# A change to a kernel

A Trainium2 kernel in raw Bass for eight cores. Each change is traced through the code before it is run; then its result is given, and at the end why.

## The inputs

From the reference program:

~~~python
kernel_name = 'mk_prb_d1_jaxref_1024_c22093'
def setup_inputs(seed: int = 0):
    np.random.seed(seed)
    _w = jnp.asarray
    def _L0_attn_setup():
        import jax, jax.numpy as jnp
        import numpy as np
        BSZ, T, DM, N = (8, 4096, 1024, 64)
        LN_EPS = 1e-05
        key = jax.random.key(seed)
        ks = jax.random.split(key, 7)
        return {'x': jax.random.normal(ks[0], (BSZ, T, DM), jnp.float32), 'log_A': jax.random.normal(ks[1], (DM, N), jnp.float32) * 0.01 - 4.0, 'B_param': jax.random.normal(ks[2], (DM, N), jnp.float32) * 0.01, 'C_param': jax.random.normal(ks[3], (DM, N), jnp.float32) * 0.01, 'D_param': jnp.ones((DM,), jnp.float32), 'log_dt': jax.random.normal(ks[4], (DM,), jnp.float32) * 0.01 - 4.0, 'ln_gamma': jnp.ones((DM,), jnp.float32), 'ln_beta': jnp.zeros((DM,), jnp.float32), 'W_out': jax.random.normal(ks[5], (DM, DM), jnp.float32) / np.sqrt(DM).astype(np.float32), 'b_out': jnp.zeros((DM,), jnp.float32)}
    _L0_attn_in = _L0_attn_setup()
    def _L0_ffn_setup():
        import jax, jax.numpy as jnp
        import numpy as np
        EMB = 1024
        FF = 4 * EMB
        def _ternary(w):
            scale = jnp.maximum(jnp.mean(jnp.abs(w)), 1e-08)
            w_t = jnp.clip(jnp.round(w / scale), -1.0, 1.0)
            return w + jax.lax.stop_gradient(w_t - w)
        key = jax.random.key(seed)
        kx, k1, k2, kb1, kb2 = jax.random.split(key, 5)
        x = jax.random.normal(kx, (4, 2048, EMB), dtype=jnp.float32)
        lim1 = 1.0 / np.sqrt(EMB)
        lim2 = 1.0 / np.sqrt(FF)
        W1 = jax.random.uniform(k1, (FF, EMB), jnp.float32, -lim1, lim1)
        b1 = jax.random.uniform(kb1, (FF,), jnp.float32, -lim1, lim1)
        W2 = jax.random.uniform(k2, (EMB, FF), jnp.float32, -lim2, lim2)
        b2 = jax.random.uniform(kb2, (EMB,), jnp.float32, -lim2, lim2)
        return {'x': x, 'W1': W1, 'b1': b1, 'W2': W2, 'b2': b2}
    _L0_ffn_in = _L0_ffn_setup()
    _d = {
        "L0_attn_x": _L0_attn_in["x"],
        "L0_attn_log_A": _L0_attn_in["log_A"],
        "L0_attn_B_param": _L0_attn_in["B_param"],
        "L0_attn_C_param": _L0_attn_in["C_param"],
        "L0_attn_D_param": _L0_attn_in["D_param"],
        "L0_attn_log_dt": _L0_attn_in["log_dt"],
        "L0_attn_ln_gamma": _L0_attn_in["ln_gamma"],
        "L0_attn_ln_beta": _L0_attn_in["ln_beta"],
        "L0_attn_W_out": _L0_attn_in["W_out"],
        "L0_attn_b_out": _L0_attn_in["b_out"],
        "L0_ffn_W1": _L0_ffn_in["W1"],
        "L0_ffn_b1": _L0_ffn_in["b1"],
        "L0_ffn_W2": _L0_ffn_in["W2"],
        "L0_ffn_b2": _L0_ffn_in["b2"],
    }
    _x0 = _d["L0_attn_x"]
    _d["L0_attn_x"] = jax.random.normal(jax.random.fold_in(jax.random.key(seed), 1), (8, 2048, 1024), dtype=_x0.dtype)
    del _x0
    return _d
~~~

## The kernel

This version passes the check below. Parts that the changes do not touch are left out, as marked.

~~~python
import math
import numpy as np
from contextlib import ExitStack
import concourse.bass as bass
import concourse.mybir as mybir
from concourse.bass_utils import run_bass_kernel_spmd
F32 = mybir.dt.float32
BF16 = mybir.dt.bfloat16
FP8 = mybir.dt.float8e4
U8 = mybir.dt.uint8
U32 = mybir.dt.uint32
AF = mybir.ActivationFunctionType
ALU = mybir.AluOpType
AX = mybir.AxisListType
T, D, NS, L, M, FF = 2048, 1024, 64, 128, 16, 4096
NU = 4
KX = 5
NKX = KX + 1
PAIRS = [(k, j) for k in range(NKX) for j in range(k + 1)]
NR = len(PAIRS)
NV = NR + NKX + 1
RW = 64
LAM0 = math.exp(-8.0)
TSn = 2048.0
EPS = 1e-5
NB, BT, NF, NP = 4, 512, 32, 16
ONE8, MINUS8 = 56.0, 184.0
NRES = 7
W1_ORDER = [7, 8, 9, 0, 10, 11, 1, 12, 13, 2, 14, 3, 4, 15, 5, 6]
W1_RANK = {p: i for i, p in enumerate(W1_ORDER)}
STREAM_SLOT = {7: 2, 8: 1, 9: 0, 10: 2, 11: 1, 12: 0, 13: 1, 14: 0, 15: 0}
STREAM_PREV = {10: 7, 11: 8, 12: 9, 13: 11, 14: 12, 15: 14}
STREAM_USE = {p: sum(1 for q in STREAM_SLOT if q < p and STREAM_SLOT[q] == STREAM_SLOT[p])
              for p in STREAM_SLOT}
NMR = 2 * NKX
CW = 256 + (NKX + 1) * NMR
RWID = 3 * 512 + 3 * 128
K_ORDER = [0, 1, NU] + list(range(2, NU))
BC_ORDER = [NU] + list(range(NU))
CUTS = [slice(0, 512), slice(512, 1024)]
LAST_CUTS = [slice(0, 512), slice(512, 768), slice(768, 1024)]
W2_ORDER = list(range(3, NP)) + [0, 1, 2]
def _host_constants():
# ... lines 44 to 62 left out
    rr = np.arange(T, dtype=np.float64)
    for k in range(NKX):
        cWE[NR + k, :] = np.cumsum(np.exp(-LAM0 * rr) * (rr / TSn) ** k / math.factorial(k))
    cWE[NR + NKX, :] = 1.0
    c["cQ"] = cQ.astype(np.float32)
    c["cWE"] = cWE.astype(np.float32)
    cC = np.zeros((128, CW))
    for hf in range(2):
        cC[64 * hf:64 * hf + 64, hf * 128:(hf + 1) * 128] = 1.0
        for k in range(NKX):
            cC[64 * hf:64 * hf + 64, 256 + k * NMR + 2 * k + hf] = 1.0
    cC[0:NMR, 256 + NKX * NMR:] = np.eye(NMR)
    c["cC"] = cC.astype(np.float32)
    c["cID"] = np.eye(128, dtype=np.float32)
    return c
def build_nc():
    nc = bass.Bass("TRN2", target_bir_lowering=False)
    def din(name, shape):
        return nc.dram_tensor(name, shape, F32, kind="ExternalInput")
    x_in = din("x", [T, D])
    abc_in = din("abc", [128, 3 * 512])
    rows_in = din("rows", [2, RWID])
    par_in = din("par", [128, NF + 24])
    wo_in = din("wo", [4, 128, 2048])
    bout = din("bout", [D])
    w1_in = din("w1", [NP, 128, 2048])
    w2_in = din("w2", [NP, 128, 2048])
    b2 = din("b2", [D])
    cP_in = din("cP", [128, (NU + 1) * 128])
    cQ_in = din("cQ", [128, M * NR])
    cWE_in = din("cWE", [NV, M * 128])
    cC_in = din("cC", [128, CW])
    cID_in = din("cID", [128, 128])
    out_t = nc.dram_tensor("out", [T, D], F32, kind="ExternalOutput")
    scr_yw = nc.dram_tensor("scr_yw", [T, D], F32)
    scr_t = nc.dram_tensor("scr_t", [128, 1], F32)
    cur = [16512]
    def place(size):
        at = cur[0]
        cur[0] = at + (size + 31) // 32 * 32
        assert cur[0] <= 229344, cur[0]
        return at
    def at(name, cols, dt, offset):
        return nc.alloc_sbuf_tensor_at(name, [128, cols], dt, offset=offset)
    a_W1Q = place(32768)
    a_W2Q = place(32768)
# ... lines 109 to 140 left out
    S = at("S", 8 * NR, F32, a_H1 + 30720)
# ... lines 142 to 144 left out
    yws = [at(f"yws{i}", D, F32, a_H2 + 16384 + 4096 * i) for i in range(2)]
    PF = at("PF", (NU + 1) * 128, F32, a_H2 + 28672)
    wv = [at("wv0", M * 128, BF16, a_H2 + 24576), at("wv1", M * 128, BF16, a_R)]
    PP = [at(f"PP{i}", (NU + 1) * 128, BF16, a_R + 4096 + 1280 * i) for i in range(2)]
# ... lines 149 to 151 left out
    lB, lC = lBC[:, 0:512], lBC[:, 512:1024]
    dte = at("dte", 512, F32, a_W2Q + 6144)
    lG = at("lG", 512, F32, a_W2Q + 8192)
    mrow = at("mrow", 512, F32, a_W2Q + 10240)
    rD = at("rD", 512, BF16, a_XT + 4096)
    selb = at("selb", 256, BF16, a_XT + 5120)
    wk = [at(f"wk{k}", 512, F32, a_W2Q + 12288 + 2048 * k) for k in range(NKX)]
    wg = [at(f"wg{k}", 512, F32, a_W2Q + 24576 + 2048 * k) for k in range(NU)]
    gh = at("gh", 512, F32, a_XT + 2048)
    rows = at("rows", RWID, F32, a_XT + 6144)
    cC = at("cCs", CW, F32, a_XT + 14336)
    xr = [at(f"xr{i}", D, F32, a_XT + 8192 * i) for i in range(2)]
    yr = [at(f"yr{i}", D, F32, a_XT + 4096 + 8192 * i) for i in range(2)]
    bo_bc = at("bo_bc", D, F32, a_XT + 16384)
# ... lines 166 to 171 left out
    def small(name, cols, dt=F32):
        return at(name, cols, dt, place(cols * (2 if dt == BF16 else 4)))
# ... lines 174 to 194 left out
    nc.const_aps.register(F32, 0.0, cst[:, 0:1])
    nc.const_aps.register(F32, 1.0, cst[:, 1:2])
    pX = nc.alloc_psum_tensor("pX", [128, 1024], F32)
    pQ = nc.alloc_psum_tensor("pQ", [128, 1024], F32)
    pY = nc.alloc_psum_tensor("pY", [128, 1024], F32)
    pW = nc.alloc_psum_tensor("pW", [128, 1024], F32)
    ptile = [pX, pQ, pY, pW]
    pA = [t_[:, hf * 512:(hf + 1) * 512] for t_ in ptile for hf in range(2)]
    xbank = [pX[:, 0:512].bitcast(BF16), pX[:, 512:1024].bitcast(BF16)]
    vbank = pQ[:, 512:1024].bitcast(BF16)
    st = ExitStack()
    def sem(name):
        return st.enter_context(nc.semaphore(name))
    def out_psum(e, n, cs):
        return ptile[0][:, 0:256] if n == 2 else ptile[e % 4][:, cs]
    def bc_row(t, off, n=128, width=D):
        return bass.AP(t, off, [[0, n], [1, width]])
    with st:
        d_rows = sem("d_rows")
        d_cC = sem("d_cC")
        d_lA = sem("d_lA")
# ... lines 216 to 235 left out
        s_cst = sem("s_cst")
        s_zero = sem("s_zero")
        s_row = sem("s_row")
        s_exp = sem("s_exp")
        s_w = sem("s_w")
        s_rD = sem("s_rD")
        s_gh = sem("s_gh")
        s_wg = sem("s_wg")
        s_bc = sem("s_bc")
        s_gm = sem("s_gm")
        s_mrow = sem("s_mrow")
        s_mev = sem("s_mev")
        s_mom = sem("s_mom")
        s_var = sem("s_var")
# ... lines 250 to 254 left out
        s_xTev = sem("s_xTev")
# ... lines 256 to 262 left out
        s_yTev = sem("s_yTev")
        s_wout = sem("s_wout")
        s_yWev = sem("s_yWev")
# ... lines 266 to 276 left out
        with nc.Block() as blk:
            @blk.sync
            def _(sy):
                sy.dma_start(rows[0:2, :], rows_in.ap()).then_inc(d_rows, 16)
                sy.dma_start(lA[:, :], abc_in.ap()[:, 0:512]).then_inc(d_lA, 16)
                sy.dma_start(lBC[:, :], abc_in.ap()[:, 512:1536]).then_inc(d_abc, 16)
                for c in range(4):
                    sy.dma_start(gx[c][:, :],
                                 x_in.ap()[c * 128:(c + 1) * 128, :]).then_inc(d_x[c], 16)
                def load_x(c):
                    sy.wait_ge(s_xn, c - 3)
                    sy.dma_start(gx[c % 4][:, :],
                                 x_in.ap()[c * 128:(c + 1) * 128, :]).then_inc(d_xl[c % 4], 16)
                def load_w1_sum(p):
                    src = w1_in.ap()[p, :, :]
                    if p < 3:
                        sy.dma_start(res1[p][:, :], src).then_inc(d_res1[p], 16)
                    elif p < NRES:
                        if p == 3:
                            sy.wait_ge(s_mom, 1)
                        sy.dma_start(kr[p - 3][:, :], src).then_inc(d_kr[p - 3], 16)
                    else:
                        sl = STREAM_SLOT[p]
                        if p in STREAM_PREV:
                            sy.wait_ge(s_ab1, W1_RANK[STREAM_PREV[p]] + 1)
                        sy.dma_start(rw[sl][:, :], src).then_inc(d_rw[sl], 16)
                load_x(4)
                load_x(5)
# ... lines 305 to 325 left out
                def load_w2_sum(i):
                    if i < 4:
                        sy.wait_ge(s_q1, 3 + i + 1)
                    else:
                        sy.wait_ge(s_ab2, i - 3)
                    sy.dma_start(kr[i % 4][:, :],
                                 w2_in.ap()[W2_ORDER[i], :, :]).then_inc(d_kr[i % 4], 16)
                def load_w2(n):
                    if n == 0:
                        sy.wait_ge(s_mm1, NF)
                    elif n == 1:
                        sy.wait_ge(s_ssm, M)
                    elif n == 2:
                        sy.wait_ge(s_mm1, 2 * NF)
                    else:
                        sy.wait_ge(s_q2, n + 1)
                    sy.dma_start(p2[n % 3][:, :], w2_in.ap()[3 + n, :, :]).then_inc(d_p2[n % 3], 16)
# ... lines 343 to 357 left out
                def load_xy(e):
                    sl = slice(e * 128, (e + 1) * 128)
                    if e >= 2:
                        sy.wait_ge(s_ep, e - 1)
                    else:
                        sy.wait_ge(s_q2, NP)
                    sy.dma_start(xr[e % 2][:, :], x_in.ap()[sl, :]).then_inc(d_xr[e % 2], 16)
                    sy.dma_start(yr[e % 2][:, :], scr_yw.ap()[sl, :]).then_inc(d_yr[e % 2], 16)
# ... lines 366 to 380 left out
            def _(gp):
                gp.memset(wv[0][:, :], 0.0)
                gp.memset(wv[1][:, :], 0.0)
                gp.memset(Va[0][:, :], 0.0)
                gp.memset(Va[1][:, :], 0.0).then_inc(s_zero, 1)
                gp.dma_start(cID[:, :], cID_in.ap()).then_inc(d_cid, 16)
                gp.dma_start(cQ[:, :], cQ_in.ap()).then_inc(d_tab, 16)
                gp.dma_start(PF[:, :], cP_in.ap()).then_inc(d_tab, 16)
                gp.wait_ge(s_zero, 1)
                gp.dma_start(wv[0][0:NV, :], cWE_in.ap()).then_inc(d_we, 16)
                gp.dma_start(wv[1][RW:RW + NV, :], cWE_in.ap()).then_inc(d_we, 16)
                gp.wait_ge(d_x[1], 16)
                for q in range(4):
                    gp.dma_start(woT[:, q * 2048:(q + 1) * 2048],
                                 wo_in.ap()[q, :, :]).then_inc(d_wo[q // 2], 16)
                def store_yw(i):
                    gp.wait_ge(s_yWev, i + 1)
                    gp.dma_start(scr_yw.ap()[i * 128:(i + 1) * 128, :],
                                 yws[i % 2][:, :]).then_inc(d_yw[i % 2], 16)
                for i in range(M):
                    store_yw(i)
            @blk.scalar
            def _(ac):
                ac.dma_start(cC[:, :], cC_in.ap()).then_inc(d_cC, 16)
                ac.dma_start(par[:, :], par_in.ap()).then_inc(d_par, 16)
                ac.wait_ge(s_cst, 1)
                ac.activation(dump[:, 0:1], cst[:, 0:1], AF.Exp)
                ac.wait_ge(d_lA, 16)
                ac.activation(lA[:, :], lA[:, :], AF.Exp).then_inc(s_exp, 1)
                ac.wait_ge(s_row, 1)
                ac.activation(dte[:, :], pY[:, 0:512], AF.Exp).then_inc(s_exp, 1)
                ac.wait_ge(s_row, 2)
                ac.activation(gh[:, :], pQ[:, 0:512], AF.Copy, bias=0.0,
                              scale=1.0).then_inc(s_gh, 1)
                ac.activation(dump[:, 1:2], cst[:, 0:1], AF.Sqrt, bias=cst[:, 2:3])
                mv3 = mv.ap().rearrange("p (c two) -> p c two", two=2)
                def gm_evict(i):
                    k = BC_ORDER[i]
                    ac.wait_ge(s_bc, i + 1)
                    ps = pW if i % 2 == 0 else pY
                    ac.activation(gm[k][:, :], ps[:, :], AF.Copy, bias=0.0,
                                  scale=1.0).then_inc(s_gm, 1)
                def sqrt1(g):
                    ac.wait_ge(s_var, g + 1)
                    ac.activation(sd.ap().unsqueeze(2)[:, 2 * g:2 * g + 2, :],
                                  mv3[:, 2 * g:2 * g + 2, 1:2], AF.Sqrt,
                                  bias=cst[:, 2:3]).then_inc(s_sq1, 1)
                def sqrt2(g):
                    ac.wait_ge(s_rs, g + 1)
                    ac.activation(sd2[:, 2 * g:2 * g + 2], y2[:, 2 * g:2 * g + 2], AF.Sqrt,
                                  bias=cst[:, 2:3]).then_inc(s_sq2, 1)
                def normalise(c):
                    ac.wait_ge(s_rs, c // 2 + 1)
                    if c >= 4:
                        ac.wait_ge(s_Q, c - 3)
                    ac.activation(xn[c % 4][:, :], gx[c % 4][:, :], AF.Identity,
                                  bias=sb[:, c:c + 1],
                                  scale=rstd[:, c:c + 1]).then_inc(s_xn, 1)
                def xT_evict(c):
                    ac.wait_ge(s_T, c + 1)
                    if c == 8:
                        ac.wait_ge(s_ab1, W1_RANK[10] + 1)
                    if c == 12:
                        ac.wait_ge(s_ab1, W1_RANK[13] + 1)
                    ac.activation(xT[:, c * 1024:(c + 1) * 1024], xbank[c % 2],
                                  AF.Copy, bias=0.0, scale=1.0).then_inc(s_xTev, 1)
                def VT_evict(c):
                    ac.wait_ge(s_vtr, c + 1)
                    if c >= 2:
                        ac.wait_ge(s_ssm, c - 1)
                    ac.activation(VTs[c % 2][:, :], vbank[:, 0:512], AF.Copy,
                                  bias=0.0, scale=1.0).then_inc(s_vt, 1)
                def abs1(n):
                    p = W1_ORDER[n]
# ... lines 455 to 469 left out
                def yT_evict(i):
                    ac.wait_ge(s_ssm, i + 1)
                    if i >= 2:
                        ac.wait_ge(s_wout, i - 1)
                    ac.activation(yT[i % 2][:, :], pY[:, :], AF.Copy,
                                  bias=0.0, scale=1.0).then_inc(s_yTev, 1)
                def yW_evict(i):
                    ac.wait_ge(s_wout, i + 1)
                    if i >= 2:
                        ac.wait_ge(d_yw[i % 2], 16 * (i // 2))
                    ac.activation(yws[i % 2][:, :], pW[:, :], AF.Copy,
                                  bias=0.0, scale=1.0).then_inc(s_yWev, 1)
                gm_evict(0)
                gm_evict(1)
                gm_evict(2)
                sqrt1(0)
                gm_evict(3)
                normalise(0)
                gm_evict(4)
                sqrt2(0)
                normalise(1)
                xT_evict(0)
                ac.wait_ge(s_mrow, 1)
                ac.activation(mrow[0:NMR, :], pQ[0:NMR, 512:1024], AF.Copy, bias=0.0,
                              scale=1.0).then_inc(s_mev, 1)
                xT_evict(1)
                sqrt1(1)
                VT_evict(0)
                normalise(2)
                sqrt2(1)
                for c in range(M):
                    yT_evict(c)
                    if c + 2 < M:
                        xT_evict(c + 2)
# ... lines 504 to 518 left out
                def gelu(b, f):
                    n = b * NF + f
                    ac.wait_ge(s_mm1, n + 1)
                    ac.activation(h[b][:, f * BT:(f + 1) * BT], pA[n % 8], AF.Gelu,
                                  bias=b1s[:, f:f + 1]).then_inc(s_gelu, 1)
                def abs2(i):
                    ac.wait_ge(d_kr[i % 4], 16 * (i // 4 + 2))
                    if i < 13:
                        dst = kr[i % 4]
                    else:
                        ac.wait_ge(s_ab2, i)
                        dst = junk
                    ac.activation(dst[:, :], kr[i % 4][:, :], AF.Abs,
                                  accum_out=ab2[:, i:i + 1]).then_inc(s_ab2, 1)
# ... lines 533 to 540 left out
            def _(dv):
# ... lines 542 to 547 left out
                mv3 = mv.ap().rearrange("p (c two) -> p c two", two=2)
                def stats(c):
                    if c < 4:
                        dv.wait_ge(d_x[c], 16)
                    else:
                        dv.wait_ge(d_xl[c % 4], 16 * (c // 4))
                    dv.bn_stats(bns[:, c * 12:c * 12 + 6], gx[c % 4][:, 0:512])
                    dv.bn_stats(bns[:, c * 12 + 6:c * 12 + 12], gx[c % 4][:, 512:1024])
                def aggregate(g):
                    dv.bn_aggr(mv[:, 4 * g:4 * g + 2], bns[:, 24 * g:24 * g + 12])
                    dv.bn_aggr(mv[:, 4 * g + 2:4 * g + 4],
                               bns[:, 24 * g + 12:24 * g + 24]).then_inc(s_var, 1)
                def stats_pair(g):
                    stats(2 * g)
                    stats(2 * g + 1)
                    dv.drain()
                    aggregate(g)
                def finish_pair(g):
                    cs = slice(2 * g, 2 * g + 2)
                    dv.wait_ge(s_sq1, g + 1)
                    dv.reciprocal(rstd[:, cs], sd[:, cs])
                    dv.drain()
                    dv.tensor_tensor(vt1.ap().unsqueeze(2)[:, cs, :], mv3[:, cs, 1:2],
                                     rstd.ap().unsqueeze(2)[:, cs, :], ALU.mult)
                    dv.scalar_tensor_tensor(sb.ap().unsqueeze(2)[:, cs, :], mv3[:, cs, 0:1], -1.0,
                                            rstd.ap().unsqueeze(2)[:, cs, :],
                                            ALU.mult, ALU.mult)
                    dv.drain()
                    dv.tensor_tensor(y2[:, cs], vt1[:, cs], rstd[:, cs],
                                     ALU.mult).then_inc(s_rs, 1)
                    dv.tensor_scalar(sa[:, cs], rstd[:, cs], 1.0, None, ALU.add)
                def finish_pair2(g):
                    cs = slice(2 * g, 2 * g + 2)
                    dv.wait_ge(s_sq2, g + 1)
                    dv.reciprocal(rstd2[:, cs], sd2[:, cs])
                    dv.drain()
                def power(k):
                    dv.tensor_tensor(wk[k][:, :], wk[k - 1][:, :], lG[:, :],
                                     ALU.mult).then_inc(s_w, 1)
                def times_gamma(k):
                    dv.tensor_tensor(wg[k][:, :], wk[k][:, :], gh[:, :],
                                     ALU.mult).then_inc(s_wg, 1)
                dv.wait_ge(d_rows, 16)
                dv.tensor_tensor(rD[0:2, :], rows[0:2, 512:1024], rows[0:2, 1024:1536], ALU.mult)
                dv.tensor_copy(selb[0:2, :], rows[0:2, 1664:1920]).then_inc(s_rD, 1)
                dv.wait_ge(s_exp, 2)
                dv.tensor_tensor(lA[:, :], lA[:, :], dte[:, :], ALU.mult)
                dv.wait_ge(d_abc, 16)
                dv.tensor_tensor(lB, lB, dte[:, :], ALU.mult)
                dv.drain()
                dv.tensor_tensor(wk[0][:, :], lC, lB, ALU.mult).then_inc(s_w, 1)
                dv.tensor_scalar(lG[:, :], lA[:, :], LAM0, -TSn, ALU.subtract, ALU.mult)
                dv.drain()
                dv.wait_ge(s_gh, 1)
                times_gamma(0)
                power(1)
                dv.drain()
                times_gamma(1)
                power(2)
                dv.drain()
                times_gamma(2)
                stats(0)
                stats(1)
                dv.drain()
                aggregate(0)
                power(3)
                dv.drain()
                times_gamma(3)
                power(4)
                dv.drain()
                power(5)
                finish_pair(0)
                v3 = [Va[i].ap().rearrange("p (b r) -> p b r", r=RW) for i in range(2)]
                m3 = mst.ap().rearrange("p (b r) -> p b r", r=NR)
                S3 = S.ap().rearrange("p (b r) -> p b r", r=NR)
                q3 = pQ[:, 0:8 * NR].rearrange("p (b r) -> p b r", r=NR)
                def make_u(c):
                    dv.wait_ge(s_xn, c + 1)
                    if c >= 2:
                        dv.wait_ge(s_ssm, c - 1)
                    for k in K_ORDER:
                        if c == 0:
                            dv.wait_ge(s_gm, BC_ORDER.index(k) + 1)
                        dv.tensor_tensor(u[c % 2][k][:, :], xn[c % 4][:, :], gm[k][:, :], ALU.mult)
                    if c == 0:
                        finish_pair2(0)
                        dv.wait_ge(d_tab, 32)
                    dv.tensor_scalar(cQs[c % 2][:, :], cQ[:, c * NR:(c + 1) * NR],
                                     rstd2[:, c:c + 1], None, ALU.mult)
                    dv.tensor_scalar(PP[c % 2][:, :], PF[:, :], rstd2[:, c:c + 1], None,
                                     ALU.mult).then_inc(s_u, 1)
                def make_V(c):
                    dv.wait_ge(s_Q, c)
                    if c == 1:
                        dv.tensor_copy(S3[:, :, :], q3).then_inc(s_S, 1)
                    else:
                        dv.tensor_tensor(S3[:, :, :], S3[:, :, :], q3, ALU.add).then_inc(s_S, 1)
                    dv.drain()
                    if c >= 2:
                        dv.wait_ge(s_vtr, c - 1)
                    dv.tensor_tensor(v3[c % 2][:, :, 0:NR], S3[:, :, :], m3[:, :, :],
                                     ALU.mult).then_inc(s_vm, 1)
                make_u(0)
                stats(2)
                stats(3)
                dv.drain()
                aggregate(1)
                make_u(1)
                finish_pair(1)
                mom = pQ[:, 0:8 * NKX].rearrange("p (k b) -> p k b", b=8)
                dv.wait_ge(s_mom, 1)
                dv.wait_ge(d_par, 16)
                dv.wait_ge(s_zero, 1)
                for i in range(2):
                    dv.tensor_tensor(
                        v3[i][:, :, NR:NR + NKX],
                        mom.rearrange("p k b -> p b k"),
                        bet8.unsqueeze(2).to_broadcast([128, 8, NKX]), ALU.mult)
                    dv.tensor_tensor(v3[i][:, :, NR + NKX:NR + NKX + 1],
                                     D8.unsqueeze(2), bet8.unsqueeze(2), ALU.mult)
                for k in range(NKX):
                    r0 = k * (k + 1) // 2
                    inst = dv.tensor_tensor(
                        m3[:, :, r0:r0 + k + 1],
                        mom[:, k, :].unsqueeze(2).to_broadcast([128, 8, k + 1]),
                        gam8.unsqueeze(2).to_broadcast([128, 8, k + 1]), ALU.mult)
                inst.then_inc(s_vm, 1)
                finish_pair2(1)
                for c in range(M):
                    if c % 2 == 1 and c // 2 + 2 < 8:
                        finish_pair(c // 2 + 2)
                    if c + 1 < M:
                        make_V(c + 1)
                    if 2 <= c + 1 < M:
# ... lines 682 to 684 left out
                    if c % 2 == 1 and c // 2 + 2 < 8:
                        finish_pair2(c // 2 + 2)
                def set_threshold(src, o):
                    dv.tensor_scalar(thr[:, o:o + 1], src, 1.0 / (FF * D), 1e-8,
                                     ALU.mult, ALU.max)
                    dv.drain()
                    dv.tensor_scalar(thr[:, o + 1:o + 2], thr[:, o:o + 1], 0.5, None, ALU.mult)
                    dv.tensor_scalar(thr[:, o + 2:o + 3], thr[:, o:o + 1], -0.5, None, ALU.mult)
                    dv.drain()
                def quant(src, dst8, dstw, p, o, done):
                    cs = slice(p * 2048, (p + 1) * 2048)
                    ws = slice(p * 512, (p + 1) * 512)
                    dv.tensor_scalar(mb[p % 2][:, :], src[:, :], thr[:, o + 2:o + 3], MINUS8,
                                     ALU.is_lt, ALU.mult)
                    dv.tensor_scalar(dst8[:, cs], src[:, :], thr[:, o + 1:o + 2], ONE8,
                                     ALU.is_gt, ALU.mult)
                    dv.drain()
                    dv.tensor_tensor(dstw[:, ws], dstw[:, ws], mbw[p % 2],
                                     ALU.bitwise_or).then_inc(done, 1)
# ... lines 704 to 734 left out
                for e in range(M):
# ... lines 736 to 746 left out
                    for n, cs in enumerate(LAST_CUTS if e == M - 1 else CUTS):
                        dv.wait_ge(s_mm2, 2 * e + n + 1)
                        inst = dv.tensor_tensor(osb[i][:, cs], out_psum(e, n, cs), xr[i][:, cs],
                                                ALU.add)
                        if e == M - 1 or n == 1:
                            inst.then_inc(s_ep, 1)
            @blk.tensor
            def _(te):
                def bc_pair(ps, src):
                    for hf in range(2):
                        inst = te.matmul(ps[:, hf * 512:(hf + 1) * 512],
                                         cC[:, hf * 128:(hf + 1) * 128], src[:, :],
                                         start=True, stop=True)
                    inst.then_inc(s_bc, 1)
                def transpose_x(c):
                    te.wait_ge(s_xn, c + 1)
                    if c >= 2:
                        te.wait_ge(s_xTev, c - 1)
                    for b in range(8):
                        inst = te.transpose(xbank[c % 2][:, b * 128:(b + 1) * 128],
                                            xn[c % 4][:, b * 128:(b + 1) * 128], cID[:, :])
                    inst.then_inc(s_T, 1)
                def chunk_Q(c):
                    te.wait_ge(s_u, c + 1)
                    if c >= 1:
                        te.wait_ge(s_S, c)
                    for b in range(8):
                        inst = te.matmul(pQ[:, b * NR:(b + 1) * NR],
                                         xn[c % 4][:, b * 128:(b + 1) * 128], cQs[c % 2][:, :],
                                         start=True, stop=True)
                    inst.then_inc(s_Q, 1)
                def transpose_V(c):
                    te.wait_ge(s_vm, c + 1)
                    if c >= 1:
                        te.wait_ge(s_vt, c)
                    for i in range(4):
                        inst = te.transpose(vbank[:, i * 128:(i + 1) * 128],
                                            Va[c % 2][:, i * 128:(i + 1) * 128], cID[:, :])
                    inst.then_inc(s_vtr, 1)
                def ssm_local(c):
                    te.wait_ge(s_u, c + 1)
                    if c >= 1:
                        te.wait_ge(s_yTev, c)
                    for hb in range(2):
                        for k in K_ORDER:
                            for b in range(4 * hb, 4 * hb + 4):
                                bs = slice(b * 128, (b + 1) * 128)
                                te.matmul(pY[:, bs], u[c % 2][k][:, bs],
                                          PP[c % 2][:, k * 128:(k + 1) * 128],
                                          start=(k == 0 and b == 4 * hb), stop=False)
                def ssm_state(c):
                    te.wait_ge(s_vt, c + 1)
                    for b in range(8):
                        inst = te.matmul(pY[:, b * 128:(b + 1) * 128],
                                         VTs[c % 2][:, (b // 2) * 128:(b // 2 + 1) * 128],
                                         wv[b % 2][:, c * 128:(c + 1) * 128],
                                         start=False, stop=(b % 4 == 3))
                    inst.then_inc(s_ssm, 1)
                def wout(i):
                    te.wait_ge(s_yTev, i + 1)
                    if i >= 1:
                        te.wait_ge(s_yWev, i)
                    for hf in range(2):
                        if i == 0:
                            te.wait_ge(d_wo[hf], 32)
                        for b in range(8):
                            q = hf * 4096 + b * 512
                            inst = te.matmul(pW[:, hf * 512:(hf + 1) * 512],
                                             yT[i % 2][:, b * 128:(b + 1) * 128],
                                             woT[:, q:q + 512],
                                             start=(b == 0), stop=(b == 7))
                    inst.then_inc(s_wout, 1)
                te.wait_ge(d_rows, 16)
                for i, dst in enumerate((pY[:, 0:512], pQ[:, 0:512])):
                    te.matmul(dst, rows[0:2, 1536:1664], rows[0:2, i * 512:(i + 1) * 512],
                              start=True, stop=True).then_inc(s_row, 1)
                te.wait_ge(s_rD, 1)
                for hf in range(2):
                    inst = te.matmul(pW[:, hf * 512:(hf + 1) * 512],
                                     selb[0:2, hf * 128:(hf + 1) * 128], rD[0:2, :],
                                     start=True, stop=True)
                inst.then_inc(s_bc, 1)
                def moment(k):
                    te.wait_ge(s_w, k + 1)
                    inst = te.matmul(pQ[0:NMR, 512:1024], cC[:, 256 + k * NMR:256 + (k + 1) * NMR],
                                     wk[k][:, :], start=(k == 0), stop=(k == NKX - 1))
                    if k == NKX - 1:
                        inst.then_inc(s_mrow, 1)
                def moment_columns():
                    te.wait_ge(s_mev, 1)
                    mom = pQ[:, 0:8 * NKX].rearrange("p (k h j) -> p j k h", h=2, j=4)
                    for j in range(4):
                        inst = te.matmul(mom[:, j, :, :], mrow[0:NMR, j * 128:(j + 1) * 128],
                                         cC[0:NMR, 256 + NKX * NMR:CW], start=True, stop=True)
                    inst.then_inc(s_mom, 1)
                te.wait_ge(d_cC, 16)
                moment(0)
                te.wait_ge(s_exp, 2)
                for k in range(NU):
                    te.wait_ge(s_wg, k + 1)
                    if k >= 1:
                        te.wait_ge(s_gm, k)
                    bc_pair(pY if k % 2 == 0 else pW, wg[k])
                te.wait_ge(d_cid, 16)
                transpose_x(0)
                for k in range(1, NKX):
                    moment(k)
                transpose_x(1)
                te.wait_ge(s_gh, 1)
                moment_columns()
                te.wait_ge(s_gm, NU + 1)
                te.wait_ge(d_we, 32)
                for c in range(M):
                    if c >= 1 and c + 1 < M:
                        chunk_Q(c)
                    ssm_local(c)
                    if c == 0:
                        transpose_V(0)
                        chunk_Q(0)
                    ssm_state(c)
                    if c + 2 < M:
                        transpose_x(c + 2)
                    if c + 1 < M:
                        transpose_V(c + 1)
                    if c >= 1:
# ... lines 872 to 874 left out
                te.matmul(pQ[:, 0:1], onesf[:, :], tot[:, 0:1],
                          start=True, stop=True).then_inc(s_sc, 1)
                wout(M - 1)
                def mm1(b, f):
                    n = b * NF + f
                    if b == 0:
                        te.wait_ge(s_q1, f // 2 + 1)
                    if n == 0:
                        te.wait_ge(s_xTev, M)
                    if n == 3:
                        te.wait_ge(s_vt, M)
                    if n == 4:
                        te.wait_ge(s_yTev, M)
                    if n == 6:
                        te.wait_ge(s_yWev, M)
                    if n >= 8:
                        te.wait_ge(s_gelu, n - 7)
                    x3 = xT[:, b * 4096:(b + 1) * 4096].rearrange("p (c k t) -> p k c t", c=4, k=8)
                    for k in range(8):
                        inst = te.matmul(pA[n % 8],
                                         w1q8[:, f * 1024 + k * 128:f * 1024 + (k + 1) * 128],
                                         x3[:, k, :, :], start=(k == 0), stop=(k == 7))
                    inst.then_inc(s_mm1, 1)
                def mm2(b):
                    for tk in range(4):
# ... lines 900 to 905 left out
                        for n, cs in enumerate(cuts):
                            if n == 2:
                                te.wait_ge(s_ep, M - 3)
                            for f in range(NF):
                                if e == 0 and cs.start == 0 and f % 2 == 0:
                                    te.wait_ge(s_q2, f // 2 + 1)
                                inst = te.matmul(
# ... lines 913 to 915 left out
                                    start=(f == 0), stop=(f == NF - 1))
                            inst.then_inc(s_mm2, 1)
                for b in range(NB):
                    for f in range(NF):
# ... lines 920 to 927 left out
    def halves(a):
        return a.reshape(2, 512, NS).transpose(0, 2, 1).reshape(128, 512)
    def cols(a):
        return a.reshape(8, 128).T
# ... lines 932 to 966 left out
~~~

## The check

Each version is built for the chip and then run in the instruction-level simulator with its race detector on. The run must end, and the outputs must be finite and agree with the reference within bounds. A version can fail by a data race, a semaphore race, a deadlock, NaN or inf, wrong values, a read of memory that it has not written, or a refusal by the build. The simulator fills memory that was never written with NaN and refuses most reads of bytes that still belong to an earlier tile.

## Change 1, to the kernel above

~~~diff
--- before.py
+++ after.py
@@ -33,7 +33,7 @@
 STREAM_USE = {p: sum(1 for q in STREAM_SLOT if q < p and STREAM_SLOT[q] == STREAM_SLOT[p])
               for p in STREAM_SLOT}
 NMR = 2 * NKX
-CW = 256 + (NKX + 1) * NMR
+CW = (NKX + 1) * NMR
 RWID = 3 * 512 + 3 * 128
 K_ORDER = [0, 1, NU] + list(range(2, NU))
 BC_ORDER = [NU] + list(range(NU))
@@ -68,10 +68,13 @@
     c["cWE"] = cWE.astype(np.float32)
     cC = np.zeros((128, CW))
     for hf in range(2):
-        cC[64 * hf:64 * hf + 64, hf * 128:(hf + 1) * 128] = 1.0
         for k in range(NKX):
-            cC[64 * hf:64 * hf + 64, 256 + k * NMR + 2 * k + hf] = 1.0
-    cC[0:NMR, 256 + NKX * NMR:] = np.eye(NMR)
+            cC[64 * hf:64 * hf + 64, k * NMR + 2 * k + hf] = 1.0
+    cC[0:NMR, NKX * NMR:] = np.eye(NMR)
+    cS = np.zeros((2 * NU, 2 * NU * 128))
+    for r in range(2 * NU):
+        cS[r, r * 128:(r + 1) * 128] = 1.0
+    c["cS"] = cS.astype(np.float32)
     c["cC"] = cC.astype(np.float32)
     c["cID"] = np.eye(128, dtype=np.float32)
     return c
@@ -92,6 +95,7 @@
     cQ_in = din("cQ", [128, M * NR])
     cWE_in = din("cWE", [NV, M * 128])
     cC_in = din("cC", [128, CW])
+    cS_in = din("cS", [2 * NU, 2 * NU * 128])
     cID_in = din("cID", [128, 128])
     out_t = nc.dram_tensor("out", [T, D], F32, kind="ExternalOutput")
     scr_yw = nc.dram_tensor("scr_yw", [T, D], F32)
@@ -156,7 +160,8 @@
     rD = at("rD", 512, BF16, a_XT + 4096)
     selb = at("selb", 256, BF16, a_XT + 5120)
     wk = [at(f"wk{k}", 512, F32, a_W2Q + 12288 + 2048 * k) for k in range(NKX)]
-    wg = [at(f"wg{k}", 512, F32, a_W2Q + 24576 + 2048 * k) for k in range(NU)]
+    sel8 = at("sel8", 2 * NU * 128, BF16, a_W2Q + 24576)
+    mrg = at("mrg", 512, BF16, a_W2Q + 26624)
     gh = at("gh", 512, F32, a_XT + 2048)
     rows = at("rows", RWID, F32, a_XT + 6144)
     cC = at("cCs", CW, F32, a_XT + 14336)
@@ -199,7 +204,8 @@
     pY = nc.alloc_psum_tensor("pY", [128, 1024], F32)
     pW = nc.alloc_psum_tensor("pW", [128, 1024], F32)
     ptile = [pX, pQ, pY, pW]
-    pA = [t_[:, hf * 512:(hf + 1) * 512] for t_ in ptile for hf in range(2)]
+    pA = [t_[:, hf * 512:(hf + 1) * 512] for t_ in (pQ, pY, pW, pX) for hf in range(2)]
+    pO = [pX if i == M - 1 else pW for i in range(M)]
     xbank = [pX[:, 0:512].bitcast(BF16), pX[:, 512:1024].bitcast(BF16)]
     vbank = pQ[:, 512:1024].bitcast(BF16)
     st = ExitStack()
@@ -239,8 +245,9 @@
         s_exp = sem("s_exp")
         s_w = sem("s_w")
         s_rD = sem("s_rD")
-        s_gh = sem("s_gh")
-        s_wg = sem("s_wg")
+        d_gh = sem("d_gh")
+        d_sel = sem("d_sel")
+        s_mrg = sem("s_mrg")
         s_bc = sem("s_bc")
         s_gm = sem("s_gm")
         s_mrow = sem("s_mrow")
@@ -280,6 +287,7 @@
                 sy.dma_start(rows[0:2, :], rows_in.ap()).then_inc(d_rows, 16)
                 sy.dma_start(lA[:, :], abc_in.ap()[:, 0:512]).then_inc(d_lA, 16)
                 sy.dma_start(lBC[:, :], abc_in.ap()[:, 512:1536]).then_inc(d_abc, 16)
+                sy.wait_ge(d_lA, 16)
                 for c in range(4):
                     sy.dma_start(gx[c][:, :],
                                  x_in.ap()[c * 128:(c + 1) * 128, :]).then_inc(d_x[c], 16)
@@ -294,6 +302,7 @@
                     elif p < NRES:
                         if p == 3:
                             sy.wait_ge(s_mom, 1)
+                            sy.wait_ge(s_bc, NU + 1)
                         sy.dma_start(kr[p - 3][:, :], src).then_inc(d_kr[p - 3], 16)
                     else:
                         sl = STREAM_SLOT[p]
@@ -384,6 +393,7 @@
                 gp.memset(Va[0][:, :], 0.0)
                 gp.memset(Va[1][:, :], 0.0).then_inc(s_zero, 1)
                 gp.dma_start(cID[:, :], cID_in.ap()).then_inc(d_cid, 16)
+                gp.dma_start(sel8[0:2 * NU, :], cS_in.ap()).then_inc(d_sel, 16)
                 gp.dma_start(cQ[:, :], cQ_in.ap()).then_inc(d_tab, 16)
                 gp.dma_start(PF[:, :], cP_in.ap()).then_inc(d_tab, 16)
                 gp.wait_ge(s_zero, 1)
@@ -401,6 +411,8 @@
                     store_yw(i)
             @blk.scalar
             def _(ac):
+                ac.dma_start(gh[0:2 * NU, :], bass.AP(rows_in, 512, [[0, NU], [RWID, 2], [1, 512]])
+                             ).then_inc(d_gh, 16)
                 ac.dma_start(cC[:, :], cC_in.ap()).then_inc(d_cC, 16)
                 ac.dma_start(par[:, :], par_in.ap()).then_inc(d_par, 16)
                 ac.wait_ge(s_cst, 1)
@@ -409,9 +421,6 @@
                 ac.activation(lA[:, :], lA[:, :], AF.Exp).then_inc(s_exp, 1)
                 ac.wait_ge(s_row, 1)
                 ac.activation(dte[:, :], pY[:, 0:512], AF.Exp).then_inc(s_exp, 1)
-                ac.wait_ge(s_row, 2)
-                ac.activation(gh[:, :], pQ[:, 0:512], AF.Copy, bias=0.0,
-                              scale=1.0).then_inc(s_gh, 1)
                 ac.activation(dump[:, 1:2], cst[:, 0:1], AF.Sqrt, bias=cst[:, 2:3])
                 mv3 = mv.ap().rearrange("p (c two) -> p c two", two=2)
                 def gm_evict(i):
@@ -477,24 +486,24 @@
                     ac.wait_ge(s_wout, i + 1)
                     if i >= 2:
                         ac.wait_ge(d_yw[i % 2], 16 * (i // 2))
-                    ac.activation(yws[i % 2][:, :], pW[:, :], AF.Copy,
+                    ac.activation(yws[i % 2][:, :], pO[i][:, :], AF.Copy,
                                   bias=0.0, scale=1.0).then_inc(s_yWev, 1)
                 gm_evict(0)
+                ac.wait_ge(s_mrow, 1)
+                ac.activation(mrow[0:NMR, :], pQ[0:NMR, 512:1024], AF.Copy, bias=0.0,
+                              scale=1.0).then_inc(s_mev, 1)
                 gm_evict(1)
+                sqrt1(0)
                 gm_evict(2)
-                sqrt1(0)
+                normalise(0)
                 gm_evict(3)
-                normalise(0)
                 gm_evict(4)
                 sqrt2(0)
                 normalise(1)
                 xT_evict(0)
-                ac.wait_ge(s_mrow, 1)
-                ac.activation(mrow[0:NMR, :], pQ[0:NMR, 512:1024], AF.Copy, bias=0.0,
-                              scale=1.0).then_inc(s_mev, 1)
+                VT_evict(0)
                 xT_evict(1)
                 sqrt1(1)
-                VT_evict(0)
                 normalise(2)
                 sqrt2(1)
                 for c in range(M):
@@ -584,9 +593,6 @@
                 def power(k):
                     dv.tensor_tensor(wk[k][:, :], wk[k - 1][:, :], lG[:, :],
                                      ALU.mult).then_inc(s_w, 1)
-                def times_gamma(k):
-                    dv.tensor_tensor(wg[k][:, :], wk[k][:, :], gh[:, :],
-                                     ALU.mult).then_inc(s_wg, 1)
                 dv.wait_ge(d_rows, 16)
                 dv.tensor_tensor(rD[0:2, :], rows[0:2, 512:1024], rows[0:2, 1024:1536], ALU.mult)
                 dv.tensor_copy(selb[0:2, :], rows[0:2, 1664:1920]).then_inc(s_rD, 1)
@@ -598,24 +604,22 @@
                 dv.tensor_tensor(wk[0][:, :], lC, lB, ALU.mult).then_inc(s_w, 1)
                 dv.tensor_scalar(lG[:, :], lA[:, :], LAM0, -TSn, ALU.subtract, ALU.mult)
                 dv.drain()
-                dv.wait_ge(s_gh, 1)
-                times_gamma(0)
                 power(1)
                 dv.drain()
-                times_gamma(1)
                 power(2)
                 dv.drain()
-                times_gamma(2)
+                power(3)
                 stats(0)
+                dv.drain()
+                power(4)
                 stats(1)
                 dv.drain()
+                power(5)
                 aggregate(0)
-                power(3)
-                dv.drain()
-                times_gamma(3)
-                power(4)
-                dv.drain()
-                power(5)
+                dv.wait_ge(s_mrow, 1)
+                dv.wait_ge(d_gh, 16)
+                dv.tensor_tensor(mrg[0:2 * NU, :], pQ[0:2 * NU, 512:1024], gh[0:2 * NU, :],
+                                 ALU.mult).then_inc(s_mrg, 1)
                 finish_pair(0)
                 v3 = [Va[i].ap().rearrange("p (b r) -> p b r", r=RW) for i in range(2)]
                 m3 = mst.ap().rearrange("p (b r) -> p b r", r=NR)
@@ -647,13 +651,6 @@
                         dv.wait_ge(s_vtr, c - 1)
                     dv.tensor_tensor(v3[c % 2][:, :, 0:NR], S3[:, :, :], m3[:, :, :],
                                      ALU.mult).then_inc(s_vm, 1)
-                make_u(0)
-                stats(2)
-                stats(3)
-                dv.drain()
-                aggregate(1)
-                make_u(1)
-                finish_pair(1)
                 mom = pQ[:, 0:8 * NKX].rearrange("p (k b) -> p k b", b=8)
                 dv.wait_ge(s_mom, 1)
                 dv.wait_ge(d_par, 16)
@@ -672,6 +669,13 @@
                         mom[:, k, :].unsqueeze(2).to_broadcast([128, 8, k + 1]),
                         gam8.unsqueeze(2).to_broadcast([128, 8, k + 1]), ALU.mult)
                 inst.then_inc(s_vm, 1)
+                make_u(0)
+                make_u(1)
+                stats(2)
+                stats(3)
+                dv.drain()
+                aggregate(1)
+                finish_pair(1)
                 finish_pair2(1)
                 for c in range(M):
                     if c % 2 == 1 and c // 2 + 2 < 8:
@@ -752,10 +756,11 @@
                             inst.then_inc(s_ep, 1)
             @blk.tensor
             def _(te):
-                def bc_pair(ps, src):
+                def bc_pair(ps, k):
                     for hf in range(2):
+                        r = 2 * k + hf
                         inst = te.matmul(ps[:, hf * 512:(hf + 1) * 512],
-                                         cC[:, hf * 128:(hf + 1) * 128], src[:, :],
+                                         sel8[0:2 * NU, r * 128:(r + 1) * 128], mrg[0:2 * NU, :],
                                          start=True, stop=True)
                     inst.then_inc(s_bc, 1)
                 def transpose_x(c):
@@ -804,22 +809,23 @@
                     inst.then_inc(s_ssm, 1)
                 def wout(i):
                     te.wait_ge(s_yTev, i + 1)
-                    if i >= 1:
+                    if i == M - 1:
+                        te.wait_ge(s_xTev, M)
+                    elif i >= 1:
                         te.wait_ge(s_yWev, i)
                     for hf in range(2):
                         if i == 0:
                             te.wait_ge(d_wo[hf], 32)
                         for b in range(8):
                             q = hf * 4096 + b * 512
-                            inst = te.matmul(pW[:, hf * 512:(hf + 1) * 512],
+                            inst = te.matmul(pO[i][:, hf * 512:(hf + 1) * 512],
                                              yT[i % 2][:, b * 128:(b + 1) * 128],
                                              woT[:, q:q + 512],
                                              start=(b == 0), stop=(b == 7))
                     inst.then_inc(s_wout, 1)
                 te.wait_ge(d_rows, 16)
-                for i, dst in enumerate((pY[:, 0:512], pQ[:, 0:512])):
-                    te.matmul(dst, rows[0:2, 1536:1664], rows[0:2, i * 512:(i + 1) * 512],
-                              start=True, stop=True).then_inc(s_row, 1)
+                te.matmul(pY[:, 0:512], rows[0:2, 1536:1664], rows[0:2, 0:512],
+                          start=True, stop=True).then_inc(s_row, 1)
                 te.wait_ge(s_rD, 1)
                 for hf in range(2):
                     inst = te.matmul(pW[:, hf * 512:(hf + 1) * 512],
@@ -828,7 +834,7 @@
                 inst.then_inc(s_bc, 1)
                 def moment(k):
                     te.wait_ge(s_w, k + 1)
-                    inst = te.matmul(pQ[0:NMR, 512:1024], cC[:, 256 + k * NMR:256 + (k + 1) * NMR],
+                    inst = te.matmul(pQ[0:NMR, 512:1024], cC[:, k * NMR:(k + 1) * NMR],
                                      wk[k][:, :], start=(k == 0), stop=(k == NKX - 1))
                     if k == NKX - 1:
                         inst.then_inc(s_mrow, 1)
@@ -837,32 +843,33 @@
                     mom = pQ[:, 0:8 * NKX].rearrange("p (k h j) -> p j k h", h=2, j=4)
                     for j in range(4):
                         inst = te.matmul(mom[:, j, :, :], mrow[0:NMR, j * 128:(j + 1) * 128],
-                                         cC[0:NMR, 256 + NKX * NMR:CW], start=True, stop=True)
+                                         cC[0:NMR, NKX * NMR:CW], start=True, stop=True)
                     inst.then_inc(s_mom, 1)
                 te.wait_ge(d_cC, 16)
-                moment(0)
+                for k in range(NKX):
+                    moment(k)
                 te.wait_ge(s_exp, 2)
-                for k in range(NU):
-                    te.wait_ge(s_wg, k + 1)
-                    if k >= 1:
-                        te.wait_ge(s_gm, k)
-                    bc_pair(pY if k % 2 == 0 else pW, wg[k])
+                te.wait_ge(d_sel, 16)
+                te.wait_ge(s_mrg, 1)
+                bc_pair(pY, 0)
+                te.wait_ge(s_gm, 1)
+                bc_pair(pW, 1)
+                moment_columns()
+                te.wait_ge(s_gm, 2)
+                bc_pair(pY, 2)
+                te.wait_ge(s_gm, 3)
+                bc_pair(pW, 3)
                 te.wait_ge(d_cid, 16)
                 transpose_x(0)
-                for k in range(1, NKX):
-                    moment(k)
+                transpose_V(0)
                 transpose_x(1)
-                te.wait_ge(s_gh, 1)
-                moment_columns()
+                chunk_Q(0)
                 te.wait_ge(s_gm, NU + 1)
                 te.wait_ge(d_we, 32)
                 for c in range(M):
                     if c >= 1 and c + 1 < M:
                         chunk_Q(c)
                     ssm_local(c)
-                    if c == 0:
-                        transpose_V(0)
-                        chunk_Q(0)
                     ssm_state(c)
                     if c + 2 < M:
                         transpose_x(c + 2)
@@ -879,12 +886,12 @@
                     n = b * NF + f
                     if b == 0:
                         te.wait_ge(s_q1, f // 2 + 1)
-                    if n == 0:
-                        te.wait_ge(s_xTev, M)
-                    if n == 3:
+                    if n == 1:
                         te.wait_ge(s_vt, M)
+                    if n == 2:
+                        te.wait_ge(s_yTev, M)
                     if n == 4:
-                        te.wait_ge(s_yTev, M)
+                        te.wait_ge(s_yWev, M - 1)
                     if n == 6:
                         te.wait_ge(s_yWev, M)
                     if n >= 8:
~~~

### Trace

1. Hunks in order.
 - `CW` shrinks from 340 to 84 columns. `cC` loses its two broadcast blocks, and host constant `cS` [8, 1024] appears with input `cS_in`.
 - `wg` is replaced by `sel8` (bf16, a_W2Q+24576) and `mrg` (bf16, a_W2Q+26624).
 - `pA` is rotated to pQ, pY, pW, pX. `pO` sends the last `wout` to pX.
 - `s_gh` and `s_wg` go; `d_gh`, `d_sel` and `s_mrg` come.
 - Sync waits `d_lA` before the x loads, and `s_bc` 5 at p == 3.
 - gpsimd loads `sel8`. Scalar loads `gh[0:8]` by DMA and its PSUM eviction of gh goes. The scalar order changes.
 - Vector drops `times_gamma`, adds the `mrg` product from pQ high, and moves the moment section before `make_u(0)`.
 - Tensor: `bc_pair` reads sel8/mrg, all moments run first, transpose_V(0) and chunk_Q(0) move up, and `wout` and `mm1` waits change.

2. Constants. The moment columns are k*12 to k*12+11, with ones at 2k+hf. The identity sits at 72:84, which is 12 columns for `np.eye(12)`. `moment` and `moment_columns` use the same offsets. All 84 columns fit.

3. Is the algebra of `bc_pair` unchanged? Before, it summed wk[k]*gh over the 64 rows of half hf. gh was constant inside a half, so that sum is moment row 2k+hf times gamma. Moment rows 0..7 cover k=0..3. The gh AP `[[0, NU], [RWID, 2], [1, 512]]` at offset 512 gives partition 2k+hf the row hf, columns 512:1024, the same slice that fed gh and rD. For k=3, hf=1, r=7: sel8 columns 896:1024 are one only in row 7. The values match; mrg is rounded to bf16 as rD already is.

4. Legality. The cS load casts fp32 to bf16 and is issued from gpsimd, where the Trainium skill's DMA page places casts. The gh load is fp32 to fp32 on scalar. Its source is [4,2,512] against a destination [8,512]: equal counts, and the destination steps partitions in dim 0 only. The shape difference is a small build risk. The mrg product has one PSUM input and both inputs start at partition 0.

5. Space and aliases. sel8 ends at +26624, where mrg starts, and mrg ends at +27648, inside the old wg area. wk5 ends at +24576. Can a kr load overwrite sel8 or mrg while bc_pair 2 or 3 reads them? The new `sy.wait_ge(s_bc, NU + 1)` holds it until all five broadcasts are done. gh occupies a_XT+2048..4096, which xT_evict(1) overwrites. That eviction waits s_T 2, and PE issues transpose_x(1) after `te.wait_ge(s_mrg, 1)`, so the gh read has finished. cC now ends at a_XT+14672; xT_evict(7) comes long after moment_columns.

6. Vector powers. power(1), drain, power(2), drain, power(3), stats(0), drain, power(4), stats(1), drain, power(5), aggregate(0). Each power reads the previous one across a drain, and aggregate(0) follows a drain after both stats. s_w reaches 6, matching `moment(5)`.

7. Broadcast PSUM chain. gm_evict(0) reads pW (s_bc 1). bc 0 writes pY after s_exp 2, so dte has been read. bc 1 writes pW after s_gm 1, bc 2 writes pY after s_gm 2, bc 3 writes pW after s_gm 3. Evictions 1..4 read pY, pW, pY, pW with s_bc 2..5. ssm_local(0) waits s_gm 5 before writing pY. Closed.

8. Can the startup deadlock? sqrt1(0) needs s_var 1, signalled before Vector waits on s_mrow. finish_pair(0) needs sqrt1(0), which is behind gm_evict(1), which needs bc 0 and so s_mrg. mrg precedes finish_pair(0). Scalar normalise(0) needs s_rs 1. moment_columns needs s_mev, signalled before gm_evict(1). Vector then waits s_mom, does the moment section and raises s_vm to 1. PE: transpose_x(0) needs s_xn 1, transpose_V(0) needs s_vm 1, transpose_x(1) needs s_xn 2, chunk_Q(0) needs s_u 1. make_u(0) needs s_gm 5 and sqrt2(0), both earlier on Scalar. Scalar VT_evict(0) gets s_vtr 1. sqrt1(1) needs s_var 2 after make_u(1), which needs only s_xn 2. normalise(2) needs finish_pair(1), which needs sqrt1(1). No cycle.

9. pQ low. moment_columns writes columns 0:48 and chunk_Q(0) writes 0:168. Are the mom reads over? chunk_Q(0) waits s_u 1, and make_u(0) now follows every mom read on Vector; s_vm 1 was also awaited. Closed.

10. pQ high. The moments end with s_mrow. Scalar's mrow copy and Vector's mrg product both wait s_mrow 1 and then read this bank at quadrant 0. PE rewrites it only in transpose_V(0), after s_mev (in moment_columns) and s_mrg, so no write is unordered with a read. The two reads are not ordered with each other. The Trainium skill's PSUM page says two engines reading one bank and quadrant at once also collide on the chip. Does anything separate them? gm_evict(0) may delay Scalar, but no semaphore does. The data stays unchanged between them, so a detector that pairs a write with another access finds nothing; one that models read-read collisions would object. This stays open as the main risk.

11. Middle and last chunks. For c=7 the loop is as before. wout(15) writes pX after `te.wait_ge(s_xTev, M)`, so both xbanks have been read. wout(14) stays in pW and yW_evict(14) may overlap wout(15) in a different tensor. yW_evict(15) reads pX after s_wout 16.

12. mm1. n=0 uses pQ low. The scalar sum in pQ[:,0:1] feeds the threshold ahead of quant, and s_q1 1 follows. Its dropped s_xTev wait is covered by wout(15) on the same queue. n=1 uses pQ high after s_vt 16. n=2,3 use pY after s_yTev 16. n=4,5 use pW after s_yWev 15. n=6,7 use pX after s_yWev 16. From n=8, s_gelu n-7 covers the same bank: n=8 waits 1, n=127 waits 120.

13. mm2 begins in pX, and the last gelu readers of pX are now n=126 and 127 rather than 120 and 121. The lines of mm2 with its gelu wait are left out, so a wait staged by bank cannot be excluded. Nothing is guessed from it.

14. Weighing. Values, startup order, aliases and the tail waits all close. The riskiest new access is the Vector read of pQ high in the mrg product: against later writes it is closed by `te.wait_ge(s_mrg, 1)`, against Scalar's read by nothing. With both accesses being reads, the forecast is that the version passes, with a data race as the next likeliest result.

Verdict before the run: it passes the check (chance of passing: 66 in 100).

### Result

The version failed with a data race.

~~~text
PsumBankConflict: PSUM bank conflict (core 0): DVE READ(pQ) and the earlier Activation READ(pQ) both use PSUM bank 3, partitions 0-31, and nothing orders them: the earlier instruction is Activation instruction #9 and engine DVE is only synchronized with Activation instructions through #6.
Prior Instruction I-457 : ACT Activation out=[dt.float32@mrow_117_set:[[512, 12], [1, 512]]] in=[dt.float32@pQ_set+512:[[1024, 12], [1, 512]], 0, 1, 0] func=ActivationFunctionType.Copy  update:S[s_mev]++1
Current Instruction I-1082 : DVE TensorTensor out=[dt.bfloat16@mrg_127_set:[[512, 8], [1, 512]]] in=[dt.float32@pQ_set+512:[[1024, 8], [1, 512]], dt.float32@gh_128_set:[[512, 8], [1, 512]]] op=AluOpType.mult  update:S[s_mrg]++1
~~~

## Trying a fix

Step 10 of the trace already found this: Activation instruction #9, the `mrow` copy, and the Vector `mrg` product both read pQ bank 3, partitions 0-31, after `s_mrow` 1. DVE is ordered only through Activation #6. The repair makes the product wait for `s_mev`, which that copy raises.

~~~diff
--- before.py
+++ after.py
@@ -618,4 +618,5 @@
                 aggregate(0)
                 dv.wait_ge(s_mrow, 1)
+                dv.wait_ge(s_mev, 1)
                 dv.wait_ge(d_gh, 16)
                 dv.tensor_tensor(mrg[0:2 * NU, :], pQ[0:2 * NU, 512:1024], gh[0:2 * NU, :],
~~~

The copy's completion raises `s_mev`, so the two reads of bank 3 become ordered. No cycle arises: before the copy Scalar needs only `s_bc` 1 and `s_mrow` 1, whose Vector inputs precede the new wait. No other printed pair of Scalar and Vector reads shares a bank unordered. The left-out waits of `mm2` remain a risk, because the rotated `pA` puts the last gelu reads in pX, where `mm2` begins. Chance of passing: 82 in 100.

The patched version failed with a data race.

~~~text
PsumBankConflict: PSUM bank conflict (core 0): Activation READ(pX) and the earlier PE WRITE(pX) both use PSUM bank 0, partitions 0-31, and nothing orders them: the earlier instruction is PE instruction #2394 and engine Activation is only synchronized with PE instructions through #2374. Two engines may not access one 2048-byte PSUM bank within the same 32-partition quadrant at the same time, reads included and whether or not their bytes overlap (here partitions 0-127 on PE and 0-127 on Activation): the bank is one single-ported RAM per partition and the hardware does not arbitrate. On trn2 the NEFF runs to completion and NRT reports TRAINIUM_NC_ERROR_TYPE_PSUM_COLLISION (NRT_EXEC_COMPLETED_WITH_ERR, code 1004), a colliding read can return corrupted data and a colliding Activation or DVE write is mostly dropped; measured for every pairing of a PE write, an Activation read or write and a DVE read or write in one block, clean across quadrants and across banks. Order the two with a semaphore wait, or put them on different banks. (neuron-cc's scheduler fences such pairs, in a pass concours
~~~

### A second try, on top of the first

The first fault is gone, and another that it hid now shows. The message, cut at its end, sets an Activation read of pX bank 0 against PE write #2394, with Activation ordered only through PE #2374. Counting the PE instructions, with one `wout` likely in each round from `c >= 1`, makes #2374 the last matmul of `mm1` n=126, so the read is its gelu. #2394 is then likely the e=0 group of `mm2`. The new `pA` line set this off: slots 6 and 7 became pX, formerly slots 0 and 1, last used at n=120 and 121. `mm2` must wait `s_gelu` 127 before pX low and 128 before pX high. The wait belongs in its cut loop; restoring `pA` would undo the intended rotation. Step 13 left this open.

~~~diff
--- before.py
+++ after.py
@@ -913,4 +913,6 @@
                             te.wait_ge(s_ep, e - 3)
                         for n, cs in enumerate(cuts):
+                            if e == 0:
+                                te.wait_ge(s_gelu, NB * NF - 1 + n)
                             if n == 2:
                                 te.wait_ge(s_ep, M - 3)
~~~

For e=0 the cuts n=0 and n=1 wait for `s_gelu` 127 and 128, exactly the last readers of pX low and high. Later groups in pQ, pY and pW follow on the same queue, so their gelu reads are over too. The PE count puts all of `mm1` before `mm2`, and no gelu needs an `mm2` result, so a deadlock is unlikely. A left-out line may still use a bank by the old layout. Chance of passing: 79 in 100.

The patched version passed the check.

The first try ran the wait for `s_mev` alone, and the first pair was no longer reported. The last run confirms the waits for `s_gelu` 127 and 128 together and tests neither of those two alone. The patched version was not run on a chip. The two patches cure real bank conflicts and keep the rotation. Making `ptile` begin with pQ is another place to mend.

In the first forecast, "Scalar needs only `s_bc` 1 and `s_mrow` 1" is false: `s_cst`, `d_lA` and `s_row` 1 come earlier. Its "No other printed pair" passed over Vector's first output read of pX against the last gelus. The second try placed both instructions with the help of left-out lines.

## Why change 1 failed

The rule is in the Trainium skill's PSUM page: two engines on one bank and quadrant must be ordered, reads included. Before the change only Scalar read bank 3 here; Vector's first pQ read, `mom`, is in bank 2 and waits for `s_mom`, which follows `s_mev`.

The second fault falls under the same rule, write against read: PE may reuse a bank only after its last reader has finished. Before the change pX held `mm1` slots 0 and 1, and slots 6 and 7, the last to be read, were pW, which `mm2` reaches three outputs later. The change moved `pA` but left `ptile` beginning with pX.

A chip would be harmed when the accesses overlap: that page measured such pairs raising `PSUM_COLLISION`, with colliding reads mostly returning wrong data. This kernel on a chip: not run.

The trace in hindsight. Step 10 found the exact pair and bank, and wrote that "no semaphore does" separate them. It left open whether the detector is one "that pairs a write with another access" or "one that models read-read collisions"; step 14 bet on the first. The page cited in step 10 includes reads against reads, and the check counts such conflicts as data races. Step 14 rested the pass on "both accesses being reads", although it said itself that nothing closes the Vector read against Scalar's.

Step 13 named the place of the second fault, the start of `mm2` in pX against the gelu reads of n=126 and 127, but drew no finding because the waits of `mm2` are left out. The first run stopped before that place; the second run showed that nothing ordered the two. Step 14's claim that "the tail waits all close" was therefore false as well. What could have been asked from the printed lines is why `pA` was rotated while `ptile` was not: a wait sized for the old order of banks would no longer cover the last readers. The patched version passes with a wait for those readers.

To carry over. When a change gives a second engine a read of a PSUM bank, check that a semaphore orders it against every other engine's access to that bank and 32-partition quadrant, reads included; two waits on the same producer's semaphore do not order the two readers. When it reorders banks, recount the last reader of each bank for the next phase that writes it.
